# A change to a kernel

A Trainium2 kernel in raw Bass. Each change is traced through the code before it is run; then its result is given, and at the end why.

## The inputs

From the reference program:

~~~python
kernel_name = 'mk_decoder_preln_d2_seqx_r8_05be36'
~~~

The reference program's inputs, by name, type and shape:

~~~text
x: float32 [16, 64, 256]
ctx_1024: float32 [16, 64, 128]
mask_BxS2_bf1: bool [16, 64]
L0_attn_W_in: float32 [1280, 256]
L0_attn_W_dt: float32 [512, 128]
L0_attn_b_dt: float32 [512]
L0_attn_conv_w: float32 [512, 1, 4]
L0_attn_conv_b: float32 [512]
L0_attn_A_log: float32 [512, 16]
L0_attn_D_param: float32 [512]
L0_attn_W_out: float32 [256, 512]
L0_xattn_Wq: float32 [256, 2048]
L0_xattn_Wk: float32 [128, 2048]
L0_xattn_Wv: float32 [128, 2048]
L0_xattn_Wo: float32 [2048, 256]
L0_xattn_gq: float32 [128]
L0_xattn_gk: float32 [128]
L0_ffn_w_router: float32 [2, 256]
L0_ffn_w_fc: float32 [2, 1024, 256]
L0_ffn_w_proj: float32 [2, 256, 1024]
L1_attn_Wqkv: float32 [768, 256]
L1_attn_b_qkv: float32 [768]
L1_attn_Wout: float32 [256, 256]
L1_attn_b_out: float32 [256]
L1_xattn_Wq: float32 [256, 2048]
L1_xattn_Wk: float32 [128, 1024]
L1_xattn_Wv: float32 [128, 1024]
L1_xattn_Wo: float32 [2048, 256]
L1_ffn_w_gate: float32 [1024, 256]
L1_ffn_w_up: float32 [1024, 256]
L1_ffn_w_down: float32 [256, 1024]
~~~

## The kernel

This version passes the check below. Parts that the changes do not touch are left out, as marked.

~~~python
from contextlib import ExitStack
import concourse.bass as bass
from concourse import mybir
F32 = mybir.dt.float32
BF16 = mybir.dt.bfloat16
U8 = mybir.dt.uint8
ALU = mybir.AluOpType
ACT = mybir.ActivationFunctionType
AX = mybir.AxisListType
B, S, D = 16, 64, 256
TOK = B * S
NT = TOK // 128
KH = D // 128
HALF = TOK // 2
# ... lines 15 to 17 left out
CD, HD, NH = 128, 128, 16
# ... lines 19 to 31 left out
        self.sem, self.n = sem, 0
# ... lines 33 to 36 left out
def work_turns(order):
    seen, turns = {"act": 0, "dve": 0}, {}
    for w, (job, by) in enumerate(order):
        seen[by] += 1
        turns[job] = (w, by, seen[by])
    return turns
def program(nc, io, out):
    ctx = ExitStack()
    with ctx:
        def sb(name, shape, dt=F32):
            return ctx.enter_context(nc.sbuf_tensor(name, shape, dt))
        sems = {}
        def sem(name):
            if name not in sems:
                sems[name] = ctx.enter_context(nc.semaphore(name))
            return sems[name]
# ... lines 53 to 55 left out
        x = sb("x", [128, NT, D])
        xn = sb("xn", [128, NT, D])
        xnT = sb("xnT", [128, KH, TOK])
        ctxT = sb("ctxT", [128, TOK])
        ctxn = sb("ctxn", [128, NT, CD])
        stats = sb("stats", [128, NT, 6])
        mv = sb("mv", [128, NT, 2])
        rstd = sb("rstd", [128, NT])
# ... lines 64 to 69 left out
        ps = ctx.enter_context(nc.psum_tensor("ps", [128, 8, 512], F32))
        region = {"A": sb("region_a", [128, 48 * 256]), "B": sb("region_b", [128, 48 * 256]),
# ... lines 72 to 74 left out
        def view(name, kb, shape, dt=F32, rows=128):
            size = 4 if dt == F32 else 2 if dt == BF16 else 1
            n = 1
            for d in shape:
                n *= d
            a = int(kb * 256)
            words = n * size // 4
            v = region[name][0:rows, a:a + words]
            if dt != F32:
                v = v.bitcast(dt)
            if len(shape) == 2:
                v = v.rearrange("p (a b) -> p a b", b=shape[1])
            if len(shape) == 3:
                v = v.rearrange("p (a b c) -> p a b c", b=shape[1], c=shape[2])
            return v
# ... lines 90 to 101 left out
        m_rest, m_dtl, m_e, m_ln, m_pos, m_acc = [view("A", 4 * i, [TOK]) for i in range(6)]
        m_below, m_sq, m_poly = m_rest, view("B", 40, [TOK]), view("B", 44, [TOK])
        m_wconv = view("B", 12, [NK, 128])
        m_xs = view("D", 0, [B, S])
        m_da = [view(r, kb, [B, S]) for r, kb in (("C", 0), ("C", 4), ("A", 24))]
# ... lines 107 to 109 left out
        m_delta = [view("C", 48 + 4 * i, [B, S]) for i in range(2)]
        m_du = view("C", 56, [TOK])
        m_braw = view("A", 28, [TOK])
        m_bb = [xn[:, 4 * i:4 * i + 4, :].rearrange("p t n -> p (t n)") for i in range(2)]
        m_zs = view("C", 60, [TOK])
        wq = view("A", 0, [KH, NH * HD])
        wk = view("A", 16, [NH * HD])
        wvT = view("A", 24, [NH, CD])
        wo = view("A", 32, [NH, D])
        wqT1 = view("A", 0, [NH, D])
        wkT1 = view("A", 16, [NKV, CD])
        wvT1 = view("A", 20, [NKV, CD])
        wo1 = view("A", 24, [NH, D])
        wvo = view("C", 0, [NH, D])
        k_sq = view("C", 16, [4, HALF])
        q_sq = view("C", 24, [4, HALF])
        k_T = view("C", 32, [4, HALF])
        k_rn = [view("D", 0, [4, S * 4]), view("B", 32, [4, S * 4])]
        q_rows = view("B", 41, [HALF])
        wqk = view("C", 16, [NH, KH, CD])
        mask_add = view("C", 32, [B // 2, S])
        mask_f = view("C", 36, [B // 2, S])
        q_T = view("C", 40, [4, HALF])
        sm_t = view("C", 48, [B, S])
# ... lines 134 to 139 stand in the diff
        f_neg = [view("C", 32 + 2 * i, [HALF]) for i in range(2)]
        f_leaky = [view("C", 36 + 2 * i, [HALF]) for i in range(2)]
        f_act = [view("C", 40 + 2 * i, [HALF]) for i in range(4)]
        f_router = view("B", 40, [KH, 2])
        a_wqkv = view("B", 32, [KH, 3 * D])
        a_wout = view("B", 38, [KH, D])
        a_bias = view("A", 40, [NH, S])
        a_bv = view("A", 44, [D])
        a_bo = view("A", 45, [D])
        a_qh = [view("C", 8 * i, [KH, TOK]) for i in range(2)]
        a_k = view("C", 16, [KH, TOK])
        a_v = view("C", 24, [NT, D])
        a_t = [view("C", 32 + 4 * i, [4, 4, S]) for i in range(2)]
        a_e = [view("C", 40 + 4 * i, [4, 4, S]) for i in range(2)]
        a_pT = [view("C", 48 + 4 * i, [4, 2, 128]) for i in range(2)]
        a_top = view("C", 56, [4, 4])
        a_den = view("C", 57, [NT, NH])
        a_o = view("B", 24, [NT, D])
        a_oT = view("D", 0, [KH, HALF])
        def a_heads(i):
            return slice(4 * (i % 4), 4 * (i % 4) + 4)
        def ln_bank(ln, g):
            return tiles2(2 + g % 2 if ln == 3 else g)
# ... lines 163 to 167 left out
        t_xr = view("A", 0, [NT, D])
        t_xqT = view("A", 8, [KH, TOK], BF16)
        t_h = [view("A", 12 + 4 * i, [HID]) for i in range(2)]
        t_gate = [view("A", 20 + 4 * i, [HID]) for i in range(2)]
        t_r = [view("A", 28 + 4 * i, [HID]) for i in range(2)]
        t_hqT = [view("A", 36 + 2 * i, [HB, 128], BF16) for i in range(2)]
        t_xsc, t_xrs, t_hsc, t_hrs, t_gsc, t_usc, t_dsc = [small[:, 8 * i:8 * i + 8] for i in (3, 4, 6, 7, 8, 9, 10)]
        magic_col, unmagic_col = small[:, 40:41], small[:, 41:42]
        def tiles2(a):
            return ps[:, a, :].rearrange("p (t n) -> p t n", t=2)
        def xt_bank(g):
            return tiles2(g if g < 2 else 4 + g)
        def pair(a):
            return ps[:, a:a + 2, :].rearrange("p a n -> p (a n)")
# ... lines 182 to 187 left out
        def inputs(u):
            return pair(2 * (u % 2))
# ... lines 190 to 199 left out
        def paired(layer, it):
            return int(layer == 0 and it < 7)
        def head_order(layer):
            order = []
            if layer == 1:
                order += [(("wvo", i, 0), "act") for i in range(NH // 2)]
                order += [(("wqk", i, 0), "act") for i in range(NH // 2)]
            for it in range(8 + 1):
                if it < 8:
                    for a in range(4):
                        order += [(("q", it, a), "act")]
                        if layer == 0:
# ... lines 212 to 214 left out
                    if layer == 0:
                        order += [(("ss", it, 0), "act"), (("ss", it, 1), "act"), (("qr", it, 0), "act")]
                if it >= 1:
                    order += [(("pT", it - 1, c), "dve") for c in range(2)]
                if it < 8 and layer == 0:
                    order += [(("qn", it, 0), "act")]
                if it >= 1:
                    order += [(("o", it - 1, n), "act") for n in range(2 * paired(layer, it - 1), 4)]
            return order
        TURNS = [work_turns(head_order(0)), work_turns(head_order(1))]
        block = ctx.enter_context(nc.Block())
        @block.sync
        def _(sp):
# ... lines 228 to 246 left out
            load(ctxn[:, :, :], io["ctxn"], "ld_x0")
# ... lines 248 to 257 left out
            for u in range(NK * DST):
# ... lines 259 to 273 left out
                if k == NK - 1 and n >= 2 and n < DST - 2:
# ... lines 275 to 277 left out
                    piece = slice(HALF * (n % 4), HALF * (n % 4) + HALF)
# ... lines 279 to 285 left out
            sp.wait_ge(sem("ln_xn"), 2 * NT)
            for name, dst in (("f_router", f_router), ("f_fc", f_fc), ("f_proj", f_proj)):
                load(dst, io[name], "ld_f")
            sp.wait_ge(sem("ln_xn"), 3 * NT)
# ... lines 290 to 302 left out
            for t in range(NT):
                sp.wait_ge(sem("y_done"), t + 1)
                sp.dma_start(out[:, t, :], x[:, t, :]).then_inc(sem("st_out"), 16)
            sp.wait_ge(sem("st_out"), 16 * NT)
        @block.gpsimd
        def _(pool):
# ... lines 309 to 321 left out
            def gate(k):
                pool.wait_ge(sem("m_yd"), k + 1)
                pool.wait_ge(sem("m_zs"), k + 1)
                pool.tensor_tensor(m_u[:, k, :], m_u[:, k, :], m_zs, ALU.mult).then_inc(sem("m_yg"), 1)
            for u in range(NK * DST - 1):
# ... lines 327 to 337 left out
                if n == 4 and k >= 1:
                    gate(k - 1)
# ... lines 340 to 347 left out
            pool.wait_ge(sem("ln_xn"), 4 * NT)
            pool.tensor_tensor(x[:, :, :], x[:, :, :], a_bo.unsqueeze(1).to_broadcast([128, NT, D]), ALU.add)\
# ... lines 350 to 353 left out
            for i in range(3):
                for c in range(4):
                    w = t_w[i][:, HALF * c:HALF * c + HALF]
# ... lines 357 to 360 left out
                    pool.tensor_scalar(t_wq[i][:, HALF * c:HALF * c + HALF], w, MAGIC, None, ALU.subtract)\
                        .then_inc(sem("t_wq"), 1)
        @block.scalar
        def _(act):
# ... lines 365 to 388 left out
            def done(what, k):
                act.wait_ge(sem("m_proj"), proj_no(what, k))
                return pair(proj_pair(what, k))
# ... lines 392 to 419 left out
            def lags(q, parts=range(DCONV)):
                src = done("x", q).rearrange("p (b t) -> p b t", t=S)
                if q:
                    act.wait_ge(sem("m_conv"), 1)
                for lag in parts:
                    rows = slice(32 * lag, 32 * lag + 32)
                    last = act.activation(m_xs[rows, :, lag:], src[rows, :, :S - lag], ACT.Copy)
# ... lines 427 to 434 left out
            act.activation(m_dtl, pair(0), ACT.Copy).then_inc(sem("m_dtl"), 1)
            act.wait_ge(sem("m_proj"), 2)
            part0(pair(2), 64)
# ... lines 438 to 440 left out
            act.activation(m_braw[0:64], pair(2)[0:64], ACT.Copy).then_inc(sem("m_braw"), 1)
# ... lines 442 to 446 left out
            for u in range(NK * DST):
# ... lines 448 to 452 left out
                act.activation(m_da[u % 3][:, :, 1:S], m_delta[k % 2][:, :, 1:S], ACT.Exp,
# ... lines 454 to 485 left out
            def cross(layer, beside):
                turns, tag = TURNS[layer], f"x{layer}"
                filled, freed = sem(tag + "_filled"), sem(tag + "_free_act")
                def bank(job):
                    w = turns[job][0]
                    act.wait_ge(filled, w + 1)
                    return ps[:, 6 + w % 2, :]
                def folded(i):
                    b = bank(("wvo", i, 0))
                    act.activation(wvo[:, 2 * i:2 * i + 2, :].rearrange("p a n -> p (a n)"), b,
                                   ACT.Copy).then_inc(freed, 1)
                if layer == 1:
                    for i in range(NH // 2):
                        folded(i)
                        beside(-1, f"fold {i}")
                    for i in range(NH // 2):
                        b = bank(("wqk", i, 0))
                        act.activation(wqk[:, 2 * i:2 * i + 2].rearrange("p a b c -> p (a b c)"), b,
                                       ACT.Copy).then_inc(freed, 1)
                        beside(-1, f"wqk {i}")
# ... lines 506 to 508 left out
                def queries(it, a):
                    b = bank(("q", it, a))
                    if layer == 0:
# ... lines 512 to 515 left out
                def keys(it, a):
                    b = bank(("k", it, a))
                    act.activation(k_sq[:, a, :], b, ACT.Square)
                    act.activation(k_T[:, a, :], b, ACT.Copy).then_inc(freed, 1)
                def key_norms(it):
                    for c in range(2):
                        b = bank(("ss", it, c))
# ... lines 523 to 526 left out
                        act.wait_ge(freed, turns[("ss", it, c)][2])
                        act.activation(rn, rn, ACT.Exp, scale=-0.5).then_inc(sem("x0_rk"), 1)
                    act.activation(q_rows, bank(("qr", it, 0)), ACT.Copy).then_inc(freed, 1)
                def query_norms(it):
                    b = bank(("qn", it, 0))
                    lnq = small[:, 96:112]
                    act.activation(lnq, b[:, 0:16], ACT.Ln, scale=1.0 / HD, bias=eps_col).then_inc(freed, 1)
                    act.wait_ge(freed, turns[("qn", it, 0)][2])
                    if it >= 1:
                        act.wait_ge(sem("x0_raw"), it)
                    act.activation(small[:, 112:128], lnq, ACT.Exp, scale=-0.5).then_inc(sem("x0_rq"), 1)
                def contexts(it):
                    if paired(layer, it):
                        act.wait_ge(sem(tag + "_c"), it + 1)
# ... lines 541 to 547 stand in the diff
                    for a in range(4):
                        if it < 8:
                            queries(it, a)
                        if it >= 1 and a == 1:
                            exps(it - 1)
                        if it < 8 and layer == 0:
                            keys(it, a)
                            if it < 2:
                                folded(4 * it + a)
                        beside(it, f"head {a}")
                    if it < 8 and layer == 0:
                        key_norms(it)
                        query_norms(it)
                    beside(it, "contexts")
                    if it >= 1:
                        contexts(it - 1)
                    beside(it, "end")
# ... lines 565 to 614 left out
            def projected(n):
                c, half, is_k = n // 4, n // 2 % 2, n % 2
                act.wait_ge(sem("a_proj"), n + 1)
                src, cs = ps[:, 4 + n if n < 4 else 6 + n % 2, :], slice(c * HALF, c * HALF + HALF)
# ... lines 619 to 632 left out
            def a_turned(i):
                if i >= 2:
                    act.wait_ge(sem("a_ctx"), i - 1)
                for c in range(2):
                    act.wait_ge(sem("a_tr"), 2 * i + c + 1)
                    act.activation(a_pT[i % 2][:, 2 * c:2 * c + 2].rearrange("p a b c -> p (a b c)"), ps[:, 6 + c, :],
                                   ACT.Copy).then_inc(sem("a_pT"), 1)
            def a_rows_turned(half):
                for g in range(2):
                    act.wait_ge(sem("a_otr"), 2 * half + g + 1)
                    act.activation(a_oT[:, :, 256 * g:256 * g + 256], tiles2(2 * half + g), ACT.Copy)\
# ... lines 644 to 675 left out
            def last_rstd(g):
                act.wait_ge(sem("ln_var"), 4 * 5 + g + 1)
                r = rstd[:, 2 * g:2 * g + 2]
                after(act.activation(r, mv[:, 2 * g:2 * g + 2, 1], ACT.Ln, bias=eps_col))
                act.activation(r, r, ACT.Exp, scale=-0.5).then_inc(sem("ln_rstd"), 1)
            def rounded_rows(g):
                act.wait_ge(sem("t_xs"), g + 1)
                for t in (2 * g, 2 * g + 1):
                    last = act.activation(t_xr[:, t, :], xn[:, t, :], ACT.Identity, scale=t_xrs[:, t:t + 1],
                                          bias=magic_col)
                last.then_inc(sem("t_xr"), 1)
            def turned_rows(g):
                act.wait_ge(sem("t_xtr"), g + 1)
                act.activation(t_xqT[:, :, 256 * g:256 * g + 256], xt_bank(g), ACT.Identity, bias=unmagic_col)\
                    .then_inc(sem("t_xT"), 1)
            def gated(s):
                act.wait_ge(sem("t_g"), s + 1)
                act.wait_ge(sem("t_sc"), s // 2 + 1)
                if s >= 2:
                    act.wait_ge(sem("t_prod"), s - 1)
                act.activation(t_gate[s % 2], pair(0), ACT.Silu, scale=t_gsc[:, s:s + 1]).then_inc(sem("t_gate"), 1)
            def rounded(t):
                act.wait_ge(sem("t_hr"), t + 1)
                if t >= 2:
                    act.wait_ge(sem("t_htr"), t - 1)
                act.activation(t_r[t % 2], t_h[t % 2], ACT.Identity, scale=t_hrs[:, t:t + 1],
                               bias=magic_col).then_inc(sem("t_round"), 1)
            def turned_products(t):
                act.wait_ge(sem("t_htr"), t + 1)
                if t >= 2:
                    act.wait_ge(sem("t_dn"), t - 1)
                act.activation(t_hqT[t % 2].rearrange("p k n -> p (k n)"), pair(2), ACT.Identity,
                               bias=unmagic_col).then_inc(sem("t_hT"), 1)
            def beside_x1(it, at):
# ... lines 710 to 717 left out
                if (it, at) == (5, "end"):
                    last_rstd(0)
                    last_rstd(1)
                if (it, at) == (6, "head 3"):
                    rounded_rows(0)
                    rounded_rows(1)
                if (it, at) == (7, "head 3"):
                    turned_rows(0)
                    turned_rows(1)
                if (it, at) == (8, "head 3"):
                    gated(0)
                if (it, at) == (8, "contexts"):
                    gated(1)
            cross(1, beside_x1)
            gated(2)
            rounded(0)
            gated(3)
# ... lines 735 to 752 stand in the diff
                    rounded(s - 1)
                turned_products(s - 2)
        @block.tensor
        def _(pe):
            def ln_turn(ln, g):
                pe.wait_ge(sem("ln_xn"), 8 * ln + 2 * g + 2)
                for k in range(KH):
                    for a in range(2):
                        last = pe.transpose(ln_bank(ln, g)[:, k, 128 * a:128 * a + 128],
                                            xn[:, 2 * g + a, 128 * k:128 * k + 128], ident[:, :])
# ... lines 763 to 770 left out
            def project(pair_at, lhs, rows=128, rhs=None, halves=KH, cs=(0, 1)):
                for c in cs:
                    for k in range(halves):
                        last = pe.matmul(ps[0:rows, pair_at + c, :], lhs(k),
                                         (rhs if rhs is not None else xnT[:, k, :])[:, c * HALF:c * HALF + HALF],
# ... lines 776 to 795 left out
            def put_b(u):
# ... lines 797 to 803 left out
                for c in range(2):
                    last = pe.matmul(ps[:, 2 * (u % 2) + c, :], sel_b[:, u % 32, :],
                                     m_sb[:, u // 32, c * HALF:c * HALF + HALF], start=True, stop=True)
                last.then_inc(sem("m_b"), 1)
            def add_state(u):
# ... lines 809 to 814 left out
                for c in range(2):
                    last = pe.matmul(ps[:, 4 + c, :], ident[:, :], m_hc[u % 3][:, c * HALF:c * HALF + HALF],
                                     start=(n == 0), stop=(n == DST - 1))
                last.then_inc(sem("m_y"), 1)
            def out_rows(t, k):
                at = tiles2(6 + t // 2 if t < 4 else t // 2)[:, t % 2, :]
# ... lines 821 to 860 left out
            for c in range(2):
                pe.wait_ge(sem("m_hc_last"), c + 1)
                pe.matmul(ps[:, 4 + c, :], ident[:, :], m_hc[(NK * DST - 1) % 3][:, c * HALF:c * HALF + HALF],
# ... lines 864 to 878 left out
            def cross(layer, beside):
                turns, tag = TURNS[layer], f"x{layer}"
                by_turn = {w: (by, n) for w, by, n in turns.values()}
                pe.wait_ge(sem("ld_" + tag), 64)
                def bank(job):
                    w = turns[job][0]
                    if w >= 2:
                        by, n = by_turn[w - 2]
                        pe.wait_ge(sem(f"{tag}_free_{by}"), n)
                    return ps[:, 6 + w % 2, :]
                filled = sem(tag + "_filled")
                wv_h, wo_h = (wvT, wo) if layer == 0 else (wvT1, wo1)
                def fold(i):
                    b = bank(("wvo", i, 0))
                    for a in range(2):
                        h = 2 * i + a
                        last = pe.matmul(b[:, 256 * a:256 * a + 256], wv_h[:, h if layer == 0 else h // 2, :],
                                         wo_h[:, h, :], start=True, stop=True)
                    last.then_inc(filled, 1)
                if layer == 1:
                    pe.wait_ge(sem("a_pT"), 16)
                    for i in range(NH // 2):
                        fold(i)
                        beside(-1, f"fold {i}")
                    for i in range(NH // 2):
                        b = bank(("wqk", i, 0))
# ... lines 905 to 909 left out
                        last.then_inc(filled, 1)
                def cols(it):
                    return slice(it // 4 * HALF, it // 4 * HALF + HALF)
                def queries(it, a):
                    h = 4 * (it % 4) + a
                    b = bank(("q", it, a))
                    for k in range(KH):
                        w = wq[:, k, HD * h:HD * h + HD] if layer == 0 else wqk[:, h, k, :]
                        last = pe.matmul(b, w, xnT[:, k, cols(it)], start=(k == 0), stop=(k == KH - 1))
                    last.then_inc(filled, 1)
                def keys(it, a):
                    h = 4 * (it % 4) + a
                    pe.matmul(bank(("k", it, a)), wk[:, HD * h:HD * h + HD], ctxT[:, cols(it)],
                              start=True, stop=True).then_inc(filled, 1)
                def key_squares(it):
                    for c in range(2):
                        b = bank(("ss", it, c))
                        pe.wait_ge(sem("x0_free_act"), turns[("k", it, 2 * c + 1)][2])
                        for a in range(2):
                            for r in range(2):
                                sq = k_sq[:, 2 * c + a, :].rearrange("p (j r k) -> p r j k", r=2, k=S)[:, r]
                                last = pe.matmul(b[64 * r:64 * r + 64, 256 * a:256 * a + 256], ones[:, 0:64], sq,
                                                 start=True, stop=True)
                        last.then_inc(filled, 1)
                def query_squares(it):
                    b = bank(("qr", it, 0))
                    for a in range(4):
                        last = pe.matmul(b[32 * a:32 * a + 32, :], ones[:, 0:32], q_sq[:, a, :], start=True, stop=True)
                    last.then_inc(filled, 1)
                def query_norms(it):
                    b = bank(("qn", it, 0))
                    pe.wait_ge(sem("x0_free_act"), turns[("qr", it, 0)][2])
# ... lines 942 to 944 left out
                    last.then_inc(filled, 1)
                def scores(it):
                    pe.wait_ge(sem(tag + "_free_act"), turns[("q", it, 3)][2])
                    if it >= 1:
                        pe.wait_ge(sem("x0_raw" if layer == 0 else "x1_t"), it)
                    elif layer == 1:
                        pe.wait_ge(sem("t_ws"), 1)
                    if it >= 1 and paired(layer, it - 1):
                        pe.wait_ge(sem(tag + "_c_free"), 2 * it)
                    if layer == 0:
                        pe.wait_ge(sem("x0_free_act"), turns[("k", it, 3)][2])
                    for a in range(4):
                        keys_T = k_T[:, a, :] if layer == 0 else ctxT[:, cols(it)]
                        for b in range(B // 2):
                            c = 256 * (a % 2) + S * (b // 2)
                            last = pe.matmul(ps[64 * (b % 2):64 * (b % 2) + 64, 4 + a // 2, c:c + S],
                                             q_T[:, a, S * b:S * b + S], keys_T[:, S * b:S * b + S],
                                             start=True, stop=True)
                    last.then_inc(sem(tag + "_s"), 1)
                def turn_probs(it):
                    pe.wait_ge(sem(tag + "_p"), it + 1)
                    for c in range(2):
                        b = bank(("pT", it, c))
                        for m in range(4):
                            at = 8 * c + 2 * m
# ... lines 970 to 999 stand in the diff
                        last.then_inc(sem(tag + "_out"), 1)
                for it in range(8 + 2):
                    beside(it, "begin")
                    for a in range(4):
                        if it < 8:
                            queries(it, a)
                            if layer == 0:
# ... lines 1007 to 1013 stand in the diff
                        key_squares(it)
                        query_squares(it)
                    beside(it, "turn")
                    if 1 <= it <= 8:
                        turn_probs(it - 1)
                    if it < 8 and layer == 0:
                        query_norms(it)
# ... lines 1021 to 1028 stand in the diff
                if half:
                    pe.wait_ge(sem("f_x"), 1)
                else:
                    pe.wait_ge(sem("ld_f"), 48)
                pe.wait_ge(sem("ln_T"), 4 * 2 + 2 * half + 2)
                for t in range(4):
                    for k in range(KH):
                        at = HALF * half + 128 * t
                        last = pe.matmul(ps[:, 0, 2 * t:2 * t + 2], xnT[:, k, at:at + 128], f_router[:, k, :],
                                         start=(k == 0), stop=(k == KH - 1))
                last.then_inc(sem("f_logit"), 1)
            def hidden(n):
                c, e, hb = n // (2 * HB), n // HB % 2, n % HB
                if n < 2:
                    pe.wait_ge(sem("x0_raw"), 8)
# ... lines 1044 to 1050 left out
                for k in range(KH):
                    last = pe.matmul(ps[:, 4 + n % 4, :], f_fc[:, k, HID * e + 128 * hb:HID * e + 128 * hb + 128],
                                     xnT[:, k, c * HALF:c * HALF + HALF], start=(k == 0), stop=(k == KH - 1))
                last.then_inc(sem("f_h"), 1)
            def expert_out(n):
# ... lines 1056 to 1065 left out
                for t in range(4):
                    last = pe.matmul(tiles2(2 * e + t // 2)[:, t % 2, :], f_act[n % 4][:, 128 * t:128 * t + 128],
# ... lines 1068 to 1070 left out
            def beside_x0(it, at):
# ... lines 1072 to 1083 left out
                if (it, at) == (8, "context"):
# ... lines 1085 to 1092 left out
            def a_project(n):
# ... lines 1094 to 1101 left out
                for k in range(KH):
                    last = pe.matmul(ps[:, 4 + n if n < 4 else 6 + n % 2, :], a_wqkv[:, k, col:col + 128],
                                     xnT[:, k, HALF * c:HALF * c + HALF], start=(k == 0), stop=(k == KH - 1))
                last.then_inc(sem("a_proj"), 1)
            def a_values(half):
                for j in (2 * half, 2 * half + 1):
                    for s in range(2):
                        for r in range(2):
                            b = 4 * j + 2 * r + s
                            for k in range(KH):
                                last = pe.matmul(tiles2(j)[64 * r:64 * r + 64, s, :], xnT[:, k, S * b:S * b + S],
                                                 a_wqkv[:, k, 2 * D:3 * D], start=(k == 0), stop=(k == KH - 1))
                    last.then_inc(sem("a_vproj"), 1)
            def a_scores(i):
# ... lines 1116 to 1122 left out
                for j in range(4):
                    for s in range(2):
                        b = 8 * half + 2 * j + s
                        for e in range(2):
                            for a in range(2):
                                rows, c = slice(64 * (g % 2) + 32 * a, 64 * (g % 2) + 32 * a + 32), 256 * e + S * j
                                last = pe.matmul(ps[64 * s:64 * s + 64, 4 + a, c:c + S],
                                                 a_qh[e][rows, g // 2, S * b:S * b + S],
                                                 a_k[rows, g // 2, S * b:S * b + S], start=True, stop=True)
                last.then_inc(sem("a_s"), 1)
            def a_turn(i):
# ... lines 1134 to 1136 left out
                for c in range(2):
                    for a in range(2):
                        for j in range(2):
                            at = 256 * a + 128 * j
                            last = pe.transpose(ps[:, 6 + c, at:at + 128],
# ... lines 1142 to 1144 left out
            def a_context(i):
# ... lines 1146 to 1148 left out
                for a in range(4):
                    c = HDS * (h0 + a)
                    for j in range(2):
                        for s in range(2):
                            for r in range(2):
                                last = pe.matmul(ps[64 * s:64 * s + 64, 2 * half + r, 256 * j + c:256 * j + c + HDS],
# ... lines 1155 to 1158 left out
            def a_turn_rows(half):
                pe.wait_ge(sem("a_o"), 2 * half + 2)
                for g in (2 * half, 2 * half + 1):
                    for k in range(KH):
                        for a in range(2):
                            last = pe.transpose(tiles2(g)[:, k, 128 * a:128 * a + 128],
                                                a_o[:, 2 * g + a, 128 * k:128 * k + 128], ident[:, :])
                    last.then_inc(sem("a_otr"), 1)
            def a_out(half):
                for g in (2 * half, 2 * half + 1):
                    pe.wait_ge(sem("a_oT"), g + 1)
                    for t in range(2):
                        at = 256 * (g % 2) + 128 * t
                        for k in range(KH):
                            last = pe.matmul(tiles2(g)[:, t, :], a_oT[:, k, at:at + 128], a_wout[:, k, :],
# ... lines 1174 to 1243 left out
            def widen(t, w, at, name):
                for c in range(2):
                    for k in range(KH):
                        last = pe.matmul(ps[:, at + c, :], t_xqT[:, k, 128 * t:128 * t + 128],
                                         w[:, k, 512 * c:512 * c + 512], start=(k == 0), stop=(k == KH - 1))
                last.then_inc(sem(name), 1)
            def gate(s):
                if s == 0:
                    pe.wait_ge(sem("t_wq"), 8)
                    pe.wait_ge(sem("t_xT"), 2)
                else:
                    pe.wait_ge(sem("t_xT"), s // 2 + 1)
                    pe.wait_ge(sem("t_gate"), s)
                widen(s, t_gate_q, 0, "t_g")
            def up(s):
                if s == 0:
                    pe.wait_ge(sem("x1_t"), 8)
                else:
                    pe.wait_ge(sem("t_prod"), s)
                widen(s, t_up_q, 4, "t_u")
            def turn_products(t):
                pe.wait_ge(sem("t_clip"), t + 1)
                if t >= 1:
                    pe.wait_ge(sem("t_hT"), t)
                else:
                    pe.wait_ge(sem("ln_var"), 4 * 5 + 4)
                for k in range(HB):
                    last = pe.transpose(ps[:, 2 + k // 4, 128 * (k % 4):128 * (k % 4) + 128],
                                        t_r[t % 2][:, 128 * k:128 * k + 128], ident[:, :])
                last.then_inc(sem("t_htr"), 1)
            def down(t):
                pe.wait_ge(sem("t_hT"), t + 1)
                if t == 0:
                    pe.wait_ge(sem("t_wq"), 12)
                if t < 2:
                    pe.wait_ge(sem("t_xT"), 3 + t)
                else:
                    pe.wait_ge(sem("y_done"), t - 1)
                for k in range(HB):
                    last = pe.matmul(ps[:, 6 + t % 2, 0:D], t_hqT[t % 2][:, k, :], t_down_q[:, k, :],
                                     start=(k == 0), stop=(k == HB - 1))
                last.then_inc(sem("t_dn"), 1)
            def beside_x1(it, at):
# ... lines 1287 to 1292 left out
                if (it, at) == (0, "head 1"):
                    ln_turn(4, 2)
                    ln_turn(4, 3)
                if (it, at) == (4, "begin"):
                    pe.wait_ge(sem("ln_T"), 4 * 4 + 4)
                if (it, at) == (7, "head 1"):
                    turn_rows(0)
                    turn_rows(1)
                if (it, at) == (8, "begin"):
                    gate(0)
                if (it, at) == (8, "head 1"):
# ... lines 1304 to 1311 stand in the diff
                    up(2)
            pe.wait_ge(sem("t_abs"), 3)
            pe.wait_ge(sem("a_t"), 8)
            pe.matmul(ps[:, 4, 0:3], ones[:, :], small[:, 13:16], start=True, stop=True).then_inc(sem("t_sum"), 1)
            cross(1, beside_x1)
            up(3)
# ... lines 1318 to 1333 stand in the diff
            step = Counted(sem("dve_step"))
            def after(ins):
                step.on(ins)
                dve.wait_ge(step.sem, step.n)
            def ln_add(ln, g, ready=None):
                if ready is not None:
                    dve.wait_ge(ready, g + 1)
                    src = tiles2(6 + g) if ln == 1 and g < 2 else tiles2(g)
                    after(dve.tensor_tensor(x[:, 2 * g:2 * g + 2, :], src, x[:, 2 * g:2 * g + 2, :], ALU.add))
                for t in (2 * g, 2 * g + 1):
                    last = dve.bn_stats(stats[:, t, :], x[:, t, :])
# ... lines 1345 to 1388 left out
            def first_step():
# ... lines 1390 to 1394 left out
                dve.tensor_copy(m_rowsT, pair(proj_pair("C", 0))).then_inc(sem("m_cT"), 1)
# ... lines 1396 to 1405 left out
            def skip(k):
                dve.wait_ge(sem("m_y"), DST * (k + 1))
                dve.scalar_tensor_tensor(out=m_u[:, k, :], in0=m_u[:, k, :], scalar=mpar[:, k, 5:6], in1=pair(4),
                                         op0=ALU.mult, op1=ALU.add).then_inc(sem("m_yd"), 1)
            rest_of(pair(2), 64)
# ... lines 1411 to 1439 left out
            cs = [slice(c * HALF, c * HALF + HALF) for c in range(2)]
# ... lines 1441 to 1447 left out
            for c in range(2):
                dve.wait_ge(sem("m_y_last"), c + 1)
                after(dve.scalar_tensor_tensor(out=m_u[:, k, cs[c]], in0=m_u[:, k, cs[c]], scalar=mpar[:, k, 5:6],
                                               in1=ps[:, 4 + c, :], op0=ALU.mult, op1=ALU.add))
                dve.tensor_tensor(m_u[:, k, cs[c]], m_u[:, k, cs[c]], m_zs[:, cs[c]], ALU.mult)\
                    .then_inc(sem("m_yg_last"), 1)
            def cross(layer, beside):
                turns, tag = TURNS[layer], f"x{layer}"
                filled, freed = sem(tag + "_filled"), sem(tag + "_free_dve")
                def bank(job):
                    w = turns[job][0]
                    dve.wait_ge(filled, w + 1)
                    return ps[:, 6 + w % 2, :]
                top, den = small[:, 128:144], small[:, 144:160]
                def over_keys(col16):
                    return col16.unsqueeze(2).to_broadcast([128, B, S])
                def shift(it):
                    s = pair(4).rearrange("p (a b) -> p a b", b=S)
                    dve.wait_ge(sem(tag + "_s"), it + 1)
                    if layer == 0:
                        dve.wait_ge(sem("x0_rq"), it + 1)
                        dve.tensor_tensor(sm_t, s, over_keys(small[:, 112:128]), ALU.mult)\
                            .then_inc(sem("x0_raw"), 1)
                        dve.wait_ge(sem("x0_raw"), it + 1)
                        dve.wait_ge(sem("x0_rk"), 2 * it + 2)
                        ins = dve.tensor_tensor(sm_t, sm_t, k_rn[it % 2].rearrange("p a (j k) -> p (a j) k", k=S),
                                                ALU.mult)
                    else:
                        by_head = mask_add[:, 4 * (it // 4):4 * (it // 4) + 4, :].unsqueeze(1)
                        ins = dve.scalar_tensor_tensor(out=sm_t.rearrange("p (a j) k -> p a j k", a=4),
                                                       in0=s.rearrange("p (a j) k -> p a j k", a=4), scalar=QSCALE,
                                                       in1=by_head.to_broadcast([128, 4, 4, S]),
# ... lines 1480 to 1484 left out
                def divide(it):
                    dve.wait_ge(sem(tag + "_exp"), it + 1)
                    if layer == 1:
                        by_head = mask_f[:, 4 * (it // 4):4 * (it // 4) + 4, :].unsqueeze(1)
                        e = sm_e.rearrange("p (a j) k -> p a j k", a=4)
                        after(dve.tensor_tensor(e, e, by_head.to_broadcast([128, 4, 4, S]), ALU.mult))
                    after(dve.tensor_reduce(den, sm_e, AX.X, ALU.add))
                    if layer == 1:
# ... lines 1493 to 1495 left out
                for it in range(1, 8 + 1):
                    shift(it - 1)
                    beside(it, "divide")
                    divide(it - 1)
                    beside(it, "turned")
                    for c in range(2):
                        dve.tensor_copy(p_T[:, 2 * c:2 * c + 2, :].rearrange("p a n -> p (a n)"),
                                        bank(("pT", it - 1, c))).then_inc(freed, 1)
                    beside(it, "end")
            lg = ps[:, 0, 0:NT].rearrange("p (t e) -> p t e", e=2)
# ... lines 1506 to 1523 left out
            def leaky(n):
                h = ps[:, 4 + n % 4, :]
# ... lines 1526 to 1530 left out
            def add_expert(done):
                c, e = (done - 1) // 2, (done - 1) % 2
                dve.wait_ge(sem("f_pr"), HB * done)
                for t in range(4):
                    tt = 4 * c + t
                    last = dve.scalar_tensor_tensor(out=x[:, tt, :], in0=tiles2(2 * e + t // 2)[:, t % 2, :],
# ... lines 1537 to 1589 left out
            def a_values(half):
                for j in (2 * half, 2 * half + 1):
                    dve.wait_ge(sem("a_vproj"), j + 1)
                    dve.tensor_tensor(a_v[:, 2 * j:2 * j + 2, :], tiles2(j),
                                      a_bv.unsqueeze(1).to_broadcast([128, 2, D]), ALU.add).then_inc(sem("a_v"), 1)
            def a_shifts(i):
# ... lines 1596 to 1599 left out
                dve.tensor_tensor(t, pair(4).rearrange("p (a b k) -> p a b k", a=4, k=S),
                                  a_bias[:, a_heads(i), :].unsqueeze(2).to_broadcast([128, 4, 4, S]),
# ... lines 1602 to 1604 left out
                dve.tensor_tensor(t, t, a_top.unsqueeze(3).to_broadcast([128, 4, 4, S]),
# ... lines 1606 to 1611 left out
            def a_divide(half):
# ... lines 1613 to 1616 left out
                for r in range(2):
                    for j in range(2):
                        t = 4 * half + 2 * j + r
                        last = dve.tensor_tensor(
                            a_o[:, t, :].rearrange("p (h d) -> p h d", d=HDS),
                            tiles2(2 * half + r)[:, j, :].rearrange("p (h d) -> p h d", d=HDS),
# ... lines 1623 to 1648 left out
            after(dve.tensor_scalar(ws, ps[:, 4, 0:3], 1.0 / (HID * D), EPS, ALU.mult, ALU.add))
# ... lines 1650 to 1662 left out
            def added_rows(g):
                dve.wait_ge(sem("x1_out"), g + 1)
                after(dve.tensor_tensor(x[:, 2 * g:2 * g + 2, :], tiles2(g), x[:, 2 * g:2 * g + 2, :], ALU.add))
                for t in (2 * g, 2 * g + 1):
                    last = dve.bn_stats(stats[:, t, :], x[:, t, :])
                after(last)
                for t in (2 * g, 2 * g + 1):
                    last = dve.bn_aggr(mv[:, t, :], stats[:, t, :])
                last.then_inc(sem("ln_var"), 1)
            def scaled_rows(g):
                c = slice(2 * g, 2 * g + 2)
                dve.wait_ge(sem("ln_rstd"), 4 * 5 + g + 1)
                for t in (2 * g, 2 * g + 1):
                    last = dve.tensor_scalar(xn[:, t, :], x[:, t, :], mv[:, t, 0:1], rstd[:, t:t + 1],
                                             ALU.subtract, ALU.mult)
                after(last)
                after(dve.tensor_reduce(t_xsc[:, c], xn[:, c, :], AX.X, ALU.max, apply_absolute_value=True))
                after(dve.tensor_scalar(t_xsc[:, c], t_xsc[:, c], 1.0 / 127.0, EPS, ALU.mult, ALU.add))
                dve.reciprocal(t_xrs[:, c], t_xsc[:, c]).then_inc(sem("t_xs"), 1)
            def clipped_rows(g):
                c = slice(2 * g, 2 * g + 2)
                dve.tensor_scalar(t_gsc[:, c], t_xsc[:, c], ws[:, 0:1], None, ALU.mult)
                dve.tensor_scalar(t_usc[:, c], t_xsc[:, c], ws[:, 1:2], None, ALU.mult).then_inc(sem("t_sc"), 1)
                dve.wait_ge(sem("t_xr"), g + 1)
                dve.tensor_scalar(t_xr[:, c, :], t_xr[:, c, :], MAGIC + 127.0, MAGIC - 128.0, ALU.min, ALU.max)\
                    .then_inc(sem("t_xc"), 1)
            def product(s):
                h, c = t_h[s % 2], slice(s, s + 1)
                dve.wait_ge(sem("t_sc"), s // 2 + 1)
                dve.wait_ge(sem("t_gate"), s + 1)
                dve.wait_ge(sem("t_u"), s + 1)
                if s >= 2:
                    dve.wait_ge(sem("t_round"), s - 1)
                dve.scalar_tensor_tensor(out=h, in0=pair(4), scalar=t_usc[:, c], in1=t_gate[s % 2],
                                         op0=ALU.mult, op1=ALU.mult).then_inc(sem("t_prod"), 1)
                dve.wait_ge(sem("t_prod"), s + 1)
                after(dve.tensor_reduce(t_hsc[:, c], h, AX.X, ALU.max, apply_absolute_value=True))
                after(dve.tensor_scalar(t_hsc[:, c], t_hsc[:, c], 1.0 / 127.0, EPS, ALU.mult, ALU.add))
                dve.reciprocal(t_hrs[:, c], t_hsc[:, c]).then_inc(sem("t_hr"), 1)
                after(dve.tensor_tensor(t_dsc[:, c], t_hsc[:, c], ws[:, 2:3], ALU.mult))
            def clipped(t):
                dve.wait_ge(sem("t_round"), t + 1)
                dve.tensor_scalar(t_r[t % 2], t_r[t % 2], MAGIC + 127.0, MAGIC - 128.0, ALU.min, ALU.max)\
                    .then_inc(sem("t_clip"), 1)
            def result(t):
                dve.wait_ge(sem("t_dn"), t + 1)
                dve.scalar_tensor_tensor(out=x[:, t, :], in0=ps[:, 6 + t % 2, 0:D], scalar=t_dsc[:, t:t + 1],
                                         in1=x[:, t, :], op0=ALU.mult, op1=ALU.add).then_inc(sem("y_done"), 1)
            def beside_x1(it, at):
                if (it, at) == (5, "end"):
                    added_rows(0)
                    added_rows(1)
                if (it, at) == (6, "divide"):
                    scaled_rows(0)
                    scaled_rows(1)
                if (it, at) == (6, "end"):
                    clipped_rows(0)
                    clipped_rows(1)
# ... lines 1721 to 1746 stand in the diff
        return a.reshape(-1, 128, a.shape[1]).transpose(1, 0, 2)
    def heads(a, n):
        return a.reshape(n, 128, a.shape[1]).transpose(1, 0, 2)
    w = i["L0_attn_W_in"]
    cut = np.cumsum([DI, DXB, DXB, DI])
    z, xb, bm, cm, dt = np.split(w, cut, axis=0)
    def grouped(a):
        return a.reshape((NK, 8, DST) + a.shape[1:]).swapaxes(1, 2).reshape(a.shape)
    cm = grouped(cm)
    z = grouped(z)
    xb = np.broadcast_to(xb.reshape(2, 1, 32, D), (2, DCONV, 32, D)).reshape(2 * 128, D)
# ... lines 1758 to 1770 left out
    ctxn = ctx.reshape(4, 2, 2, S, CD).transpose(1, 3, 0, 2, 4).reshape(128, NT, CD)
    row = np.arange(96)[:, None] % 32
    sel_b = np.repeat((row == np.arange(32)[None, :])[:, :, None], 128, axis=2)
    pos = np.arange(1 - S, 1)
    slope = 0.5 ** (np.arange(1, NH + 1) * (8.0 / NH))
    causal = np.arange(S)[None, None, :] <= (np.arange(128) % S)[:, None, None]
# ... lines 1777 to 1780 left out
    r = {
        "x": i["x"].reshape(NT, 128, D).transpose(1, 0, 2),
        "ctxT": ctx.reshape(TOK, CD).T, "ctxn": ctxn,
# ... lines 1784 to 1806 left out
def kernel(**inputs):
# ... lines 1808 to 1815 left out
    out = nc.dram_tensor("out_x", (128, NT, D), F32, kind="ExternalOutput").ap()
    program(nc, io, out)
    got = run_bass_kernel_spmd(nc, [arrays], core_ids=[0]).results[0]["out_x"]
    return np.ascontiguousarray(np.asarray(got).transpose(1, 0, 2)).reshape(B, S, D)
~~~

## The check

Each version is built for the chip and then run in the instruction-level simulator with its race detector on. The run must end, and the outputs must be finite and agree with the reference within bounds. A version can fail by a data race, a semaphore race, a deadlock, NaN or inf, wrong values, a read of memory that it has not written, or a refusal by the build. The simulator fills memory that was never written with NaN and refuses most reads of bytes that still belong to an earlier tile.

## Change 1, to the kernel above

~~~diff
--- before.py
+++ after.py
@@ -134,6 +134,7 @@
         sm_e = view("C", 52, [B, S])
         mask_u8 = view("C", 60, [B, S], U8)
         o_T = view("C", 56, [4, HALF])
+        o_Ts = [[o_T, o_T], [o_T, view("A", 40, [4, HALF])]]
         p_T = view("B", 44, [4, 256])
         f_fc = view("B", 0, [KH, 2 * HID])
         f_proj = view("B", 16, [2 * HB, D])
@@ -541,7 +542,7 @@
                     for n in range(4):
                         own = paired(layer, it) and n < 2
                         b = ps[:, 4 + n, :] if own else bank(("o", it, n))
-                        act.activation(o_T.rearrange("p a (t s n) -> p t s a n", s=2, n=S)[:, n],
+                        act.activation(o_Ts[layer][it % 2].rearrange("p a (t s n) -> p t s a n", s=2, n=S)[:, n],
                                        b.rearrange("p (s a n) -> p s a n", s=2, a=4), ACT.Copy)\
                             .then_inc(sem(tag + "_c_free") if own else freed, 1)
                 for it in range(8 + 1):
@@ -735,18 +736,21 @@
             exp_tables()
             last_rstd(2)
             rounded(1)
+            rounded_rows(2)
+            last_rstd(3)
             turned_products(0)
-            last_rstd(3)
-            rounded_rows(2)
             rounded(2)
+            turned_rows(2)
+            gated(4)
             turned_products(1)
             rounded_rows(3)
-            turned_rows(2)
-            gated(4)
             rounded(3)
             turned_products(2)
+            gated(5)
             turned_rows(3)
-            for s in range(5, NT + 2):
+            rounded(4)
+            turned_products(3)
+            for s in range(6, NT + 2):
                 if s < NT:
                     gated(s)
                 if s <= NT:
@@ -970,30 +974,28 @@
                             last = pe.transpose(b[:, 128 * m:128 * m + 128],
                                                 sm_t[:, at:at + 2, :].rearrange("p a b -> p (a b)"), ident[:, :])
                         last.then_inc(filled, 1)
-                def context(it):
-                    pe.wait_ge(sem(tag + "_free_dve"), turns[("pT", it, 1)][2])
-                    if paired(layer, it):
-                        pe.wait_ge(sem("x0_raw"), it + 1)
-                    def half_batch(b, r, m, s):
-                        mov = p_T[64 * r:64 * r + 64, :, 128 * m + S * s:128 * m + S * s + S]
-                        return pe.matmul(b.rearrange("p (s a q) -> p s a q", s=2, a=4)[:, s],
-                                         ctxn[64 * r:64 * r + 64, 4 * (it // 4) + 2 * m + s, :], mov,
-                                         start=True, stop=True)
-                    for m in range(2):
-                        own = paired(layer, it) and m == 0
-                        banks = [ps[:, 4 + r, :] if own else bank(("o", it, 2 * m + r)) for r in range(2)]
-                        for s in range(2):
-                            for r in range(2):
-                                last = half_batch(banks[r], r, m, s)
-                                if s and not own:
-                                    last.then_inc(filled, 1)
-                        if own:
-                            last.then_inc(sem(tag + "_c"), 1)
+                def context(it, m):
+                    if m == 0:
+                        pe.wait_ge(sem(tag + "_free_dve"), turns[("pT", it, 1)][2])
+                        if paired(layer, it):
+                            pe.wait_ge(sem("x0_raw"), it + 1)
+                    own = paired(layer, it) and m == 0
+                    banks = [ps[:, 4 + r, :] if own else bank(("o", it, 2 * m + r)) for r in range(2)]
+                    for s in range(2):
+                        for r in range(2):
+                            mov = p_T[64 * r:64 * r + 64, :, 128 * m + S * s:128 * m + S * s + S]
+                            last = pe.matmul(banks[r].rearrange("p (s a q) -> p s a q", s=2, a=4)[:, s],
+                                             ctxn[64 * r:64 * r + 64, 4 * (it // 4) + 2 * m + s, :], mov,
+                                             start=True, stop=True)
+                            if s and not own:
+                                last.then_inc(filled, 1)
+                    if own:
+                        last.then_inc(sem(tag + "_c"), 1)
                 def project_out(it, t):
                     if t == 0:
                         pe.wait_ge(sem(tag + "_free_act"), turns[("o", it, 3)][2])
                     for a in range(4):
-                        last = pe.matmul(tiles2(2 * (it // 4) + t // 2)[:, t % 2, :], o_T[:, a, 128 * t:128 * t + 128],
+                        last = pe.matmul(tiles2(2 * (it // 4) + t // 2)[:, t % 2, :], o_Ts[layer][it % 2][:, a, 128 * t:128 * t + 128],
                                          wvo[:, 4 * (it % 4) + a, :], start=(it % 4 == 0 and a == 0 and t % 2 == 0),
                                          stop=(it % 4 == 3 and a == 3), skip_group_check=True)
                     if t % 2 and it % 4 == 3:
@@ -1007,7 +1009,7 @@
                                 keys(it, a)
                                 if it < 2:
                                     fold(4 * it + a)
-                        if it >= 2:
+                        if it >= 2 and (layer == 0 or it >= 8 or a < 2):
                             project_out(it - 2, a)
                         beside(it, f"head {a}")
                     if it < 8 and layer == 0:
@@ -1021,8 +1023,13 @@
                     if it < 8 and layer == 1:
                         scores(it)
                     beside(it, "context")
-                    if 1 <= it <= 8:
-                        context(it - 1)
+                    for m in range(2):
+                        if 1 <= it <= 8:
+                            context(it - 1, m)
+                        if layer == 1 and 2 <= it < 8:
+                            project_out(it - 2, 2 + m)
+                        if m == 0:
+                            beside(it, "pair")
                     if it < 8 and layer == 0:
                         scores(it)
             def route(half):
@@ -1304,8 +1311,9 @@
                     up(0)
                 if (it, at) == (8, "context"):
                     gate(1)
+                if (it, at) == (8, "pair"):
+                    up(1)
                 if (it, at) == (9, "begin"):
-                    up(1)
                     gate(2)
                 if (it, at) == (9, "head 1"):
                     gate(3)
@@ -1318,16 +1326,21 @@
             turn_products(0)
             turn_rows(2)
             turn_products(1)
+            gate(4)
+            up(4)
             down(0)
-            gate(4)
+            gate(5)
+            turn_products(2)
             turn_rows(3)
-            for s in range(4, NT + 3):
+            for s in range(5, NT + 3):
                 if s < NT:
                     up(s)
                 if s + 1 < NT:
                     gate(s + 1)
                 if s <= NT + 1:
                     turn_products(s - 2)
+                if s == 5:
+                    down(1)
                 down(s - 3)
         @block.vector
         def _(dve):
@@ -1721,26 +1734,28 @@
             cross(1, beside_x1)
             product(0)
             product(1)
+            added_rows(2)
             clipped(0)
-            added_rows(2)
             product(2)
+            scaled_rows(2)
+            added_rows(3)
             clipped(1)
-            added_rows(3)
-            scaled_rows(2)
+            clipped_rows(2)
             product(3)
-            clipped_rows(2)
             scaled_rows(3)
             clipped(2)
+            product(4)
             clipped_rows(3)
-            for s in range(4, NT + 3):
+            clipped(3)
+            result(0)
+            for s in range(5, NT + 3):
                 if s < NT:
                     product(s)
                 if s <= NT:
                     clipped(s - 1)
-                if s == 4:
-                    result(0)
-                if s >= 4:
-                    result(s - 3)
+                if s == 5:
+                    result(1)
+                result(s - 3)
 def layouts(i):
     import numpy as np
     def kparts(a):
~~~

### Trace

1. The diff, hunk by hunk.
   - Views: adds `o_Ts`. Layer 0 always uses `o_T` (C 56). Layer 1 uses `o_T` for even `it` and `view("A", 40, [4, HALF])` for odd `it`.
   - ACT `contexts`: writes `o_Ts[layer][it % 2]`.
   - ACT tail: `rounded_rows(2)`, `last_rstd(3)`, `turned_rows(2)`, `gated(4)`, `gated(5)`, `rounded(4)` and `turned_products(3)` are reordered; the loop starts at 6.
   - PE `context(it, m)`: split in two. `project_out` reads `o_Ts`.
   - PE heads: layer 1, 2 <= it < 8, keeps t = 0, 1 there; t = 2, 3 move behind the two context halves. A new "pair" hook is added.
   - PE `beside_x1`: `up(1)` moves from (9, begin) to (8, pair).
   - PE tail: `gate(4), up(4), down(0), gate(5), turn_products(2), turn_rows(3)`; the loop starts at 5, with `down(1)` at s = 5.
   - DVE tail: reordered to match; the loop starts at 5.

2. Does the new view fit? 4·512 words is 8 KiB, so it spans A 40 to 48 KiB. Its last word is 40·256 + 2048 = 12288 = 48·256, exactly the region's end. ACT already writes SBUF in this form.

3. Who else holds A 40..48? `a_bias` (40..44), `a_bv` (44) and `a_bo` (45) do, as does layer 0's `wo`. The t_ views printed end at `t_hqT`, 36+2i, each 8·128·2 = 2 KiB, so at 40. `wo1` is 24..40. The first write to the new view is ACT's contexts(1), at its iteration 2, behind PE `filled` counts. PE runs `pe.wait_ge(sem("a_t"), 8)` before cross(1), which covers the shifts that read `a_bias`. Pool's `a_bo` add changes x before the ln 4 that feeds cross(1)'s `xnT`; its increment and waiter are left out. The `t_w` and `t_wq` views are also left out, so nothing is claimed about them.

4. Is `o_Ts` overwritten before its reader finishes? In PE iteration it, project_out(it-2, 2) and (it-2, 3) read parity it%2. ACT contexts(it-1), running beside them, writes the other parity. Contexts(it) reuses this parity in iteration it+1 and waits on `filled` for ("o", it, 0), which PE issues after project_out(it-2, 3). The Trainium skill's tensor engine page says matmuls complete in program order, so that count covers the reads. Try it = 7: project_out(5, 3) reads slot 1 in PE iteration 7, and contexts(7) writes slot 1 in iteration 8 behind ("o", 7, 0). Try it = 8: project_out(6) reads slot 0 in the heads while contexts(7) writes slot 1. Iteration 9 reads slot 1 after the ("o", 7, 3) wait in t = 0.

5. Does the bank ring order still match `head_order`? Layer 1 still claims q×4, pT×2, o×4. `project_out` claims no ring bank, and context m = 0 claims o0, o1 while m = 1 claims o2, o3, as before. Layer 0 has the same sequence: the project_out move is guarded by `layer == 1`, and the paired m = 0 half still increments `_c` once, on its last matmul.

6. Do the accumulation groups survive? For it%4 == 0, t = 0 starts one bank and t = 2 the other; t = 1 and t = 3 carry no start. The order t = 0, 1, 2, 3 within each `it` is kept, so no later start clears a partial sum. In layer 1 contexts write only banks 6 and 7.

7. `x1_out` now reaches 2 at the end of PE iteration 5. DVE's added_rows(1) at (5, end) waits for it, and ACT's last_rstd(1) waits for DVE. Is there a cycle? PE's context(4, 1) needs o(4, 0) and o(4, 1) freed by ACT contexts(4), which precede ACT's "end"; the pT copies precede DVE's "end". The chain is acyclic.

8. `up(1)` at (8, pair) waits t_prod >= 1. Product(0) is the first DVE work after cross(1). It needs t_gate 1 (ACT gated(0), iteration 8 head 3), t_u 1 (up(0), head 1) and t_sc. DVE leaves cross(1) after the pT(7) copies, which need only turn_probs(7). ACT gated(1) needs gate(1), issued at (8, context). None needs context(7, 1). Banks 4 and 5 were read by shift(7), which up(0)'s x1_t >= 8 covers, then by product(0), which t_prod covers.

9. Tail by hand, first part. DVE finishes products 0 and 1. added_rows(2) gets x1_out 3 from project_out(7, 1). ACT does gated(2) and rounded(0), so clipped(0) proceeds. PE's gate(3) has t_gate 3 and up(2) has t_prod 2. Product(2) gives t_prod 3, freeing up(3). ACT gated(3) and last_rstd(2) (ln_var 23) let scaled_rows(2) run. added_rows(3) takes ln_var to 24, releasing turn_products(0). ACT rounded(1) and rounded_rows(2) (t_xs 3) precede clipped(1) and clipped_rows(2), giving t_sc 3 and t_xc 3.

10. Second part. Product(3) has t_u 4, t_gate 4 and t_round 2. ACT: last_rstd(3), turned_products(0) on t_htr 1, rounded(2), then turned_rows(2) after turn_rows(2), giving t_xT 3. PE: turn_products(1) on t_hT 1, gate(4) on t_xT 3 and t_gate 4, up(4) on t_prod 4, down(0). gate(5) wants t_gate 5; gated(4) has t_g 5, t_sc 3 and t_prod 3. DVE: scaled_rows(3), clipped(2), product(4) on t_u 5, t_gate 5, t_round 3. ACT: turned_products(1), rounded_rows(3) on t_xs 4; DVE clipped_rows(3) gets t_xr 4. Rounded(3) gives clipped(3), and result(0) has t_dn 1.

11. Third part. PE turn_products(2) has t_clip 3 and t_hT 2; turn_rows(3) has t_xc 4 available (its waits are left out). ACT: turned_products(2), gated(5) on t_g 6, turned_rows(3), rounded(4) on t_hr 5. PE s = 5: up(5) on t_prod 5, gate(6) on t_xT 4 and t_gate 6, turn_products(3), down(1) on t_hT 2 and t_xT 4, down(2) on t_hT 3 and y_done 1. ACT turned_products(3) then has t_htr 4 and t_dn 2. DVE s = 5: product(5), clipped(4), result(1), result(2). At s = 6, down(3) needs y_done 2, which is met. The last trips run turn_products(7), down(7), result(7). Each index 0..7 occurs once on every engine.

12. Could a reordered tail reuse a buffer early? `t_gate` is guarded by t_prod >= s-1, `t_h` by t_round >= s-1, `t_r` by t_htr >= t-1 and `t_hqT` by t_dn >= t-1. Banks 2, 3 are guarded by t_hT >= t, bank 7 before down(1) by t_xT 4, and bank 6 before down(2) by y_done. These waits travel inside the helpers, so the moves drop none.

13. Weighing. No printed line yields a race or a cycle. The riskiest new access is ACT's write to A 40..48; its reuse is closed by the `filled` wait on ("o", it, 0), and its first use largely by the a_t 8 wait. What remains is an unseen user of A 40. The forecast is that the version passes.

Verdict before the run: it passes the check (chance of passing: 84 in 100).

### Result

The version passed the check. It also gave the right result on a Trainium2 chip.

## Why change 1 passed

A near version deadlocked:

~~~text
DeadlockException: Deadlock detected!
simulate(): machine quiescent with 39 timeline(s) still parked — deadlock:
  core 0 I-1933: parked on SemWait { wait: SyncWait { sync_type: semaphore, id: 207, ant_name: Some("t_xtr"), wait_mode: sem_ge_imm, wait_value: Some(4), wait_reg: None }, receive_overhead_ns: 8 }
  core 0 I-281: parked on SemWait { wait: SyncWait { sync_type: semaphore, id: 136, ant_name: Some("y_done"), wait_mode: sem_ge_imm, wait_value: Some(2), wait_reg: None }, receive_overhead_ns: 0 }
[cut]
~~~

From that version to this one:

~~~diff
--- before.py
+++ after.py
@@ -1332,5 +1332,4 @@
             gate(5)
             turn_products(2)
-            down(1)
             turn_rows(3)
             for s in range(5, NT + 3):
@@ -1341,4 +1340,6 @@
                 if s <= NT + 1:
                     turn_products(s - 2)
+                if s == 5:
+                    down(1)
                 down(s - 3)
         @block.vector
@@ -1748,5 +1749,4 @@
             clipped(3)
             result(0)
-            result(1)
             for s in range(5, NT + 3):
                 if s < NT:
@@ -1754,4 +1754,6 @@
                 if s <= NT:
                     clipped(s - 1)
+                if s == 5:
+                    result(1)
                 result(s - 3)
 def layouts(i):
~~~

The easiest place to break was the TensorE tail, where `down(1)` moves relative to `turn_rows(3)`. For t < 2, `down` runs `pe.wait_ge(sem("t_xT"), 3 + t)`, so `down(1)` needs `t_xT` >= 4. The fourth increment comes from ScalarE's `turned_rows(3)`, which first runs `act.wait_ge(sem("t_xtr"), g + 1)`, that is 4. TensorE supplies that count from `turn_rows(3)`.

The near version issued `down(1)` before `turn_rows(3)` on the same queue. TensorE then waited for `t_xT` 4, ScalarE for `t_xtr` 4, and neither could advance. The message names the `t_xtr` wait for 4. The TensorE wait is not in the printed part, but the code makes it the likely partner. The parked `y_done` wait for 2 is a follower, likely the output loop's `sp.wait_ge(sem("y_done"), t + 1)` at t = 1: `result(0)` gave 1, and `result(1)` needs `t_dn` 2.

Here `turn_rows(3)` stands before the loop, and `if s == 5:` puts `down(1)` after it. It also comes after `gate(6)`, which itself waits for `t_xT` 4. On ScalarE, `turned_rows(3)` comes before `turned_products(3)`, whose `t_dn` >= 2 needs `down(1)`, so no cycle closes there. That each wait must be met by work not queued behind it follows from the code.

The trace in hindsight. The forecast was right. Steps 10 and 11 decided it: they put `turn_rows(3)` before s = 5 and gave `down(1)` "t_hT 2 and t_xT 4". Step 12 names the same `t_xT` 4 wait as the guard of bank 7. The weighing in step 13 chose the new `o_Ts` slot at A 40 as the riskiest access, while the near version's failure lay in the tail order. Step 3 rested on left-out lines for `t_w`, `t_wq` and the Pool add, and step 11 on the left-out waits of `turn_rows`. The pass settles, for this check, that no unseen user of A 40 to 48 KiB collides and that those waits are met. The separate chip run gave the right result.

To carry over. When a tail of software-pipelined calls is reordered across engines, take each moved call's wait, find which engine's call raises that count, and follow that call's own wait back to check that it does not depend on something queued behind the moved call.
